# Softmax denominators: full accumulation on the vector engine, a one-row sum matmul, and a DRAM round trip for the reciprocals

A Trainium2 kernel in raw Bass for eight cores, reviewed for correctness before it was run.

## The reference

~~~python
import numpy as np
import jax
import jax.numpy as jnp
def _softmax(x, axis=-1):
    return jax.nn.softmax(x, axis=axis)
def _gelu(x):
    return jax.nn.gelu(x, approximate=True)
def _silu(x):
    return jax.nn.silu(x)
def _sigmoid(x):
    return jax.nn.sigmoid(x)
def _layernorm(x, axis=-1, eps=1e-5):
    m = jnp.mean(x, axis=axis, keepdims=True)
    v = jnp.var(x, axis=axis, keepdims=True)
    return (x - m) / jnp.sqrt(v + eps)
def _scatter_add(tgt, idx, src, axis=0):
    return tgt.at[idx].add(src)
def _segment_sum(src, seg, n):
    return jax.ops.segment_sum(src, seg, n)
kernel_name = 'mk_seq_postln_d1_jaxref_4096_18357c'
def setup_inputs(seed: int = 0):
    np.random.seed(seed)
    _w = jnp.asarray
    def _L0_attn_setup():
        import jax, jax.numpy as jnp
        import numpy as np
        NUM_HEADS = 32
        NUM_KV_HEADS = 8
        HEAD_DIM = 128
        HIDDEN = 4096
        BLOCK_SIZE = 16
        NUM_BLOCKS = 512
        BLOCKS_PER_REQ = 256
        B, S = (1, 2048)
        ROPE_BASE = 10000.0
        def _rope_cos_sin(seq_len, dim, dtype):
            inv_freq = 1.0 / ROPE_BASE ** (jnp.arange(0, dim, 2, dtype=jnp.float32) / dim)
            t = jnp.arange(seq_len, dtype=jnp.float32)
            freqs = jnp.outer(t, inv_freq)
            emb = jnp.concatenate([freqs, freqs], -1)
            return (jnp.cos(emb).astype(dtype), jnp.sin(emb).astype(dtype))
        def _rotate_half(x):
            d = x.shape[-1] // 2
            return jnp.concatenate([-x[..., d:], x[..., :d]], axis=-1)
        key = jax.random.key(seed)
        ks = jax.random.split(key, 6)
        sc = 0.02
        return {'hidden_states': jax.random.normal(ks[0], (B, S, HIDDEN), jnp.float32), 'k_cache': jax.random.normal(ks[1], (NUM_BLOCKS, NUM_KV_HEADS, BLOCK_SIZE, HEAD_DIM), jnp.float32), 'v_cache': jax.random.normal(ks[2], (NUM_BLOCKS, NUM_KV_HEADS, BLOCK_SIZE, HEAD_DIM), jnp.float32), 'Wq': jax.random.normal(ks[3], (HIDDEN, HIDDEN), jnp.float32) * sc, 'Wo': jax.random.normal(ks[4], (HIDDEN, HIDDEN), jnp.float32) * sc, 'block_table': jax.random.randint(ks[5], (BLOCKS_PER_REQ,), 0, NUM_BLOCKS, jnp.int32)}
    _L0_attn_in = _L0_attn_setup()
    def _L0_ffn_setup():
        import jax, jax.numpy as jnp
        import numpy as np
        UNITS = 4096
        INPUT_SIZE = 4096
        COMPRESSED = INPUT_SIZE * UNITS // 8
        key = jax.random.key(seed)
        k1, k2 = jax.random.split(key)
        x = jax.random.normal(k1, (2, 4096, INPUT_SIZE), dtype=jnp.float32)
        kernel = jax.random.randint(k2, (COMPRESSED,), -1, 2, dtype=jnp.int32).astype(jnp.int8)
        return {'x': x, 'kernel': kernel}
    _L0_ffn_in = _L0_ffn_setup()
    _d = {
        "L0_attn_hidden_states": _L0_attn_in["hidden_states"],
        "L0_attn_k_cache": _L0_attn_in["k_cache"],
        "L0_attn_v_cache": _L0_attn_in["v_cache"],
        "L0_attn_Wq": _L0_attn_in["Wq"],
        "L0_attn_Wo": _L0_attn_in["Wo"],
        "L0_attn_block_table": _L0_attn_in["block_table"],
        "L0_ffn_kernel": _L0_ffn_in["kernel"],
    }
    _x0 = _d["L0_attn_hidden_states"]
    _d["L0_attn_hidden_states"] = jax.random.normal(jax.random.fold_in(jax.random.key(seed), 1), (4, 4096, 4096), dtype=_x0.dtype)
    del _x0
    return _d
def reference(L0_attn_hidden_states, L0_attn_k_cache, L0_attn_v_cache, L0_attn_Wq, L0_attn_Wo, L0_attn_block_table, L0_ffn_kernel):
    def _L0_attn_ref(hidden_states, k_cache, v_cache, Wq, Wo, block_table):
        import jax, jax.numpy as jnp
        import numpy as np
        NUM_HEADS = 32
        NUM_KV_HEADS = 8
        HEAD_DIM = 128
        HIDDEN = 4096
        BLOCK_SIZE = 16
        NUM_BLOCKS = 512
        BLOCKS_PER_REQ = 256
        B, S = (1, 2048)
        ROPE_BASE = 10000.0
        def _rope_cos_sin(seq_len, dim, dtype):
            inv_freq = 1.0 / ROPE_BASE ** (jnp.arange(0, dim, 2, dtype=jnp.float32) / dim)
            t = jnp.arange(seq_len, dtype=jnp.float32)
            freqs = jnp.outer(t, inv_freq)
            emb = jnp.concatenate([freqs, freqs], -1)
            return (jnp.cos(emb).astype(dtype), jnp.sin(emb).astype(dtype))
        def _rotate_half(x):
            d = x.shape[-1] // 2
            return jnp.concatenate([-x[..., d:], x[..., :d]], axis=-1)
        Bq, Sq, D = hidden_states.shape
        q = (hidden_states @ Wq.T).reshape(Bq, Sq, NUM_HEADS, HEAD_DIM).transpose(0, 2, 1, 3)
        cos, sin = _rope_cos_sin(Sq, HEAD_DIM, q.dtype)
        q = q * cos[None, None] + _rotate_half(q) * sin[None, None]
        kv_len = BLOCKS_PER_REQ * BLOCK_SIZE
        K = k_cache[block_table].transpose(1, 0, 2, 3).reshape(NUM_KV_HEADS, kv_len, HEAD_DIM)
        V = v_cache[block_table].transpose(1, 0, 2, 3).reshape(NUM_KV_HEADS, kv_len, HEAD_DIM)
        factor = NUM_HEADS // NUM_KV_HEADS
        K = jnp.repeat(K, factor, axis=0)[None]
        V = jnp.repeat(V, factor, axis=0)[None]
        scores = jnp.einsum('bhsd,bhkd->bhsk', q, K) / jnp.sqrt(jnp.asarray(HEAD_DIM, q.dtype))
        attn = jax.nn.softmax(scores, axis=-1)
        ctx = jnp.einsum('bhsk,bhkd->bhsd', attn, V)
        ctx = ctx.transpose(0, 2, 1, 3).reshape(Bq, Sq, D)
        return ctx @ Wo.T
    def _L0_ffn_ref(x, kernel):
        import jax, jax.numpy as jnp
        import numpy as np
        UNITS = 4096
        INPUT_SIZE = 4096
        COMPRESSED = INPUT_SIZE * UNITS // 8
        w = jnp.broadcast_to(kernel[None, :], (8, COMPRESSED))
        w = w.astype(jnp.float32).reshape(INPUT_SIZE, UNITS)
        return x @ w
    x = L0_attn_hidden_states
    x = _layernorm(x + _L0_attn_ref(x, L0_attn_k_cache, L0_attn_v_cache, L0_attn_Wq, L0_attn_Wo, L0_attn_block_table), axis=-1)
    x = _layernorm(x + _L0_ffn_ref(x, L0_ffn_kernel), axis=-1)
    return x
~~~

## The kernel before

This version passed the check below.

~~~python
import contextlib
import numpy as np
import ml_dtypes
import concourse.bass as bass
import concourse.mybir as mybir
from concourse.bass import IndirectOffsetOnAxis
from concourse.bass_utils import run_bass_kernel_spmd
F32 = mybir.dt.float32
BF16 = mybir.dt.bfloat16
I32 = mybir.dt.int32
I8 = mybir.dt.int8
AF = mybir.ActivationFunctionType
ALU = mybir.AluOpType
NCORES = 8
T = 2048
D = 4096
NH = 32
HD = 128
NKV = 8
NBLK, BS, NSEL = 512, 16, 256
HT = T // 2
NSTEP = 16
NU = 32
UNITS = NSTEP * 4 * NU
NROW = T // 128
NG = 4
NOB = 16
SCALE = float(np.float32(1.0) / np.float32(np.sqrt(np.float32(128.0))))
CSHIFT = 10.0
EPS = 1e-5
SEQ = 4096
_NC_CACHE = None
def _host_tables(core):
    inv_freq = (np.float32(1.0) /
                np.power(np.float32(10000.0),
                         np.arange(0, HD, 2, dtype=np.float32) / np.float32(HD)))
    t = np.arange(SEQ, dtype=np.float32)
    freqs = np.outer(t, inv_freq).astype(np.float32)
    emb = np.concatenate([freqs, freqs], -1)
    cos = np.cos(emb).astype(np.float32)
    sin = np.sin(emb).astype(np.float32)
    off = (core % 2) * T
    cosT = np.ascontiguousarray(cos[off:off + T].T)
    sinT = np.ascontiguousarray(sin[off:off + T].T)
    sinT[64:] = -sinT[64:]
    return cosT.astype(ml_dtypes.bfloat16), sinT.astype(ml_dtypes.bfloat16)
def _staged_order():
    pro = ([("x", i) for i in range(4)] + [("wq", 0)] + [("x", i) for i in range(4, 8)]
           + [("wq", 1), ("k", 0), ("wq", 2)])
    heads = [[] for _ in range(64)]
    heads[0] = [("wq", 3), ("wq", 4)]
    heads[1] = [("k", 1), ("wq", 5)]
    heads[2] = [("wq", 6), ("wq", 7)]
    heads[3] = [("wq", 8), ("wq", 9)]
    for hd in range(4, 27):
        if hd % 4 == 1:
            heads[hd].append(("k", hd // 4 + 1))
            continue
        if hd % 4 == 2:
            heads[hd].append(("wq", hd + 5))
        if hd + 6 < 32:
            heads[hd].append(("wq", hd + 6))
    heads[28] = [("x", 8), ("x", 9)]
    heads[29] = [("x", 10), ("x", 11), ("x", 12)]
    heads[30] = [("x", 13), ("x", 14), ("x", 15), ("k", 8)]
    for hd in range(32, 64):
        heads[hd].append(("wo", hd - 32))
        if hd % 4 == 1 and hd // 4 + 1 < NSTEP:
            heads[hd].append(("k", hd // 4 + 1))
    return pro, heads
PRO, HEADS = _staged_order()
ITEM = {it: k for k, it in enumerate(PRO + [it for one in HEADS for it in one])}
STAGED = {}
_seen = [0, 0]
for _it, _k in ITEM.items():
    _seen[_k % 2] += 32 if _it[0] == "k" else 16
    STAGED[_it] = _seen[_k % 2]
def _moved(it):
    return 16 * (ITEM[it] // 2 + 1)
def _proj(u):
    if u >= 0 and u % NU == 1:
        u += 1
    if u < 992:
        return min(2048, 96 + 2 * (u + 1) + min(96, max(0, u - 31)))
    if u < 1024:
        return 2048 + 3 * (u - 991)
    return min(4096, 2144 + 2 * (u - 1023))
ROTATE = {}
for _u in range(UNITS):
    for _t in range(_proj(_u - 1) // 32, _proj(_u) // 32):
        ROTATE.setdefault(_u + 1, []).append(_t)
NPE = 28
NV = NPE // 2
def _free(u):
    hd, j = divmod(u, NU)
    if j >= NPE:
        return "p_sum", 2 * (hd + 1)
    return "v_acc", NV * hd + max(1, j // 2)
def _sum_bank(hd, half):
    if hd == 63:
        return 7 - half
    return 7 - (_proj((hd + 1) * NU + (5, 7)[half] - 1) // 32) % 2
def _std(row, second):
    if row < 12:
        return 2 * row + second + 1
    return 24 + 4 * ((row - 12) // 2) + 2 * second + row % 2 + 1
class _Mem:
    pass
SEMS = (
    "d_const", "d_stg0", "d_stg1", "d_tr0", "d_tr1", "d_v0", "d_v1", "d_cs",
    "d_wst0", "d_wst1", "d_wl0", "d_wl1", "d_wos", "d_wb0", "d_wb1", "d_cx0", "d_cx1",
    "d_ct0", "d_ct1", "d_ct2", "d_ct3", "d_z0", "d_z1", "d_xs0", "d_xs1", "d_y0", "d_y1",
    "d_fk",
    "p_a", "p_s", "p_ctx", "p_sum", "p_w", "p_f",
    "a_e", "a_cx", "a_sq", "a_std",
    "v_idx", "v_ro", "v_q", "v_acc", "v_rec", "v_cx", "v_w", "v_l", "v_p1", "v_fold", "v_f", "v_p4",
    "v_y",
)
def sync_program(e, m):
    def slot(it):
        return m.stg[ITEM[it] % 2]
    def transpose(it, out):
        e.wait_ge(m.d_stg[ITEM[it] % 2], STAGED[it])
        e.dma_start(out=out, in_=slot(it), transpose=True).then_inc(m.d_tr[ITEM[it] % 2], 16)
    def x_block(i):
        if i == 8:
            e.wait_ge(m.p_a, 64)
        o = (i % 8) * 128
        transpose(("x", i), m.xT.rearrange("p (c t) -> p c t", t=HT)[:, :, o:o + 128])
    def wq_block(n):
        if n >= 2:
            e.wait_ge(m.p_a, 2 * n - 2)
            e.wait_ge(m.d_wst[n % 2], 16 * min(n // 2, 16))
        if n < 32:
            transpose(("wq", n), m.wqT[n % 2].rearrange("p (c o) -> p c o", o=128))
        else:
            e.dma_start(out=m.wqT[n % 2], in_=m.wqTs[n - 32, :, :]).then_inc(m.d_wl[n % 2], 16)
    def wq_store(n):
        e.wait_ge(m.d_tr[ITEM["wq", n] % 2], _moved(("wq", n)))
        e.dma_start(out=m.wqTs[n, :, :], in_=m.wqT[n % 2]).then_inc(m.d_wst[n % 2], 16)
    def k_block(s):
        if s >= 2:
            e.wait_ge(m.p_s, 128 * (s - 1))
        transpose(("k", s), m.K[s % 2].rearrange("p (c q) -> p c q", q=128))
    def wo_block(i):
        if i:
            e.wait_ge(m.d_wos, 16 * i)
        transpose(("wo", i), m.wor.rearrange("p (c o) -> p c o", o=128))
    def wo_store(i):
        e.wait_ge(m.d_tr[ITEM["wo", i] % 2], _moved(("wo", i)))
        e.dma_start(out=m.woTs[i, :, :], in_=m.wor).then_inc(m.d_wos, 16)
    def cx_store(hd):
        s, h = divmod(hd, 4)
        head = (s % 8) * 4 + h
        t0 = (s // 8) * HT
        e.wait_ge(m.v_cx, hd + 1)
        e.dma_start(out=m.ctx_s[head, :, t0:t0 + HT], in_=m.ctxn[hd % 2]
                    ).then_inc(m.d_cx[hd % 2], 16)
    def tables(half):
        if half:
            e.wait_ge(m.v_ro, 64)
        t0 = half * HT
        e.dma_start(out=m.cos, in_=m.cos_in[:, t0:t0 + HT]).then_inc(m.d_cs, 16)
        e.dma_start(out=m.sin, in_=m.sin_in[:, t0:t0 + HT]).then_inc(m.d_cs, 16)
    def wo_load(blk):
        if blk < 2:
            e.wait_ge(m.p_a, 128)
        else:
            e.wait_ge(m.p_w, 4 * (blk - 1))
        if blk < NOB:
            e.wait_ge(m.d_wos, 16 * (2 * blk + 2))
        b = blk % NOB
        for h in range(2):
            e.dma_start(out=m.woT[blk % 2][:, h * 4096:(h + 1) * 4096],
                        in_=m.woTs[2 * b + h, :, :]).then_inc(m.d_wb[blk % 2], 16)
    def cx_load(row):
        g, r = divmod(row, 4)
        if g:
            e.wait_ge(m.p_w, ((g - 1) * NOB + NOB - 1) * 4 + r + 1)
        for k in range(2):
            e.wait_ge(m.d_cx[k], 16 * (16 if row < 8 else 32))
        e.dma_start(out=m.ctxT[r].rearrange("p (h t) -> p h t", t=128),
                    in_=m.ctx_s[:, :, row * 128:(row + 1) * 128].rearrange("h d t -> d h t")
                    ).then_inc(m.d_ct[r], 16)
    def x_load(row):
        if row < 2:
            e.wait_ge(m.p_sum, 128)
            e.wait_ge(m.v_cx, 64)
            for k in range(2):
                e.wait_ge(m.d_cx[k], 16 * 32)
        else:
            e.wait_ge(m.d_y[row % 2], 16 * (row // 2))
        e.dma_start(out=m.z[row % 2], in_=m.x_in[row * 128:(row + 1) * 128, :]
                    ).then_inc(m.d_z[row % 2], 16)
    def xs_transpose(row):
        e.wait_ge(m.v_fold, row + 1)
        if row >= 2:
            e.wait_ge(m.p_f, 2 * (row - 2) + 2)
        e.dma_start(out=m.xsT[row % 2].rearrange("p (c t) -> p c t", t=128),
                    in_=m.xsb[row % 2], transpose=True).then_inc(m.d_xs[row % 2], 16)
    def y_store(row):
        e.wait_ge(m.v_y, row + 1)
        e.dma_start(out=m.y_out[row * 128:(row + 1) * 128, :], in_=m.z[row % 2]
                    ).then_inc(m.d_y[row % 2], 16)
    e.dma_start(out=m.idx[:, :], in_=m.bt_in.rearrange("(b p) -> p b", p=128),
                allow_slow_non_contiguous=True).then_inc(m.d_const, 16)
    e.dma_start(out=m.ones[:, :], in_=m.ones_c).then_inc(m.d_const, 16)
    e.dma_start(out=m.onesb[:, :], in_=m.onesb_c).then_inc(m.d_const, 16)
    e.dma_start(out=m.konst[:, :], in_=m.konst_c).then_inc(m.d_const, 16)
    tables(0)
    for i in range(4):
        x_block(i)
    wq_block(0)
    for i in range(4, 8):
        x_block(i)
    wq_block(1)
    k_block(0)
    wq_store(0)
    wq_block(2)
    wq_store(1)
    wq_store(2)
    for hd in range(64):
        if hd < 28 and hd != 2:
            n = hd + 3 if hd == 0 else hd + 3 if hd == 1 else hd + 4
            wq_block(n)
            wq_store(n)
        if hd == 2:
            wq_block(5)
            wq_store(5)
        if hd in (28, 29):
            wq_block(hd + 4)
        if hd == 32:
            wq_block(34)
        if hd == 29:
            for i in range(8, 11):
                x_block(i)
            tables(1)
        if hd == 30:
            x_block(12)
            x_block(13)
        if hd:
            cx_store(hd - 1)
        if hd == 2:
            wq_block(6)
            wq_store(6)
        if hd == 29:
            x_block(11)
        if hd == 30:
            x_block(14)
            x_block(15)
        if 32 <= hd < 61:
            wq_block(hd + 3)
        if hd == 30:
            k_block(8)
        elif hd % 4 == 1 and hd // 4 + 1 < NSTEP and hd != 29:
            k_block(hd // 4 + 1)
        if hd >= 32:
            if hd > 32:
                wo_store(hd - 33)
            wo_block(hd - 32)
        if hd == 62:
            wo_load(0)
            wo_load(1)
            for row in range(4):
                cx_load(row)
    wo_store(31)
    cx_store(63)
    for g in range(NG):
        for b in range(NOB):
            if g and b % 3 == 1 and b < 12:
                xs_transpose((g - 1) * 4 + b // 3)
            if g and b % 3 == 1 and 4 <= b <= 13:
                y_store((g - 1) * 4 + b // 3 - 1)
            if b == 14:
                x_load(g * 4)
            if g and b in (2, 5, 8):
                x_load((g - 1) * 4 + b // 3 + 1)
            if g * NOB + b + 2 < NG * NOB:
                wo_load(g * NOB + b + 2)
            if b == NOB - 1 and g + 1 < NG:
                for r in range(4):
                    cx_load((g + 1) * 4 + r)
    for row in (12, 14):
        if row == 14:
            x_load(14)
        x_load(row + 1)
        xs_transpose(row)
        xs_transpose(row + 1)
        y_store(row)
        y_store(row + 1)
    e.wait_ge(m.d_y[0], 16 * 8)
    e.wait_ge(m.d_y[1], 16 * 8)
def gpsimd_program(e, m):
    def stage(it):
        k = ITEM[it]
        kind, i = it
        if k >= 2:
            e.wait_ge(m.d_tr[k % 2], 16 * (k // 2))
        if kind != "k":
            src = {"x": m.x_in, "wq": m.wq_in, "wo": m.wo_in}[kind]
            e.dma_start(out=m.stg[k % 2], in_=src[i * 128:(i + 1) * 128, :]
                        ).then_inc(m.d_stg[k % 2], 16)
            return
        hk = i % NKV
        if i == 0:
            e.wait_ge(m.v_idx, 16)
        for b in range(2):
            e.indirect_dma_start(m.stg[k % 2][:, b * 2048:(b + 1) * 2048], None,
                                 m.kc_in.rearrange("b h r d -> (b h) (r d)"),
                                 IndirectOffsetOnAxis(m.idxh[:, b * 8 + hk:b * 8 + hk + 1], 0)
                                 ).then_inc(m.d_stg[k % 2], 16)
        if i >= 2:
            e.wait_ge(m.p_ctx, 128 * (i - 1))
        for b in range(2):
            e.indirect_dma_start(m.V[i % 2][:, b * 2048:(b + 1) * 2048], None,
                                 m.vc_in.rearrange("b h r d -> (b h) (r d)"),
                                 IndirectOffsetOnAxis(m.idxh[:, b * 8 + hk:b * 8 + hk + 1], 0)
                                 ).then_inc(m.d_v[i % 2], 16)
    for it in PRO:
        stage(it)
    for one in HEADS:
        for it in one:
            stage(it)
    e.wait_ge(m.p_ctx, UNITS)
    for c in range(4):
        e.dma_start(out=m.fw[:, c * 4096:(c + 1) * 4096],
                    in_=m.fk_in[c * 128:(c + 1) * 128, :]).then_inc(m.d_fk, 16)
def tensor_program(e, m):
    PA = m.PA
    in_bank = {6: None, 7: None}
    sums_in = {6: 0, 7: 0}
    sums = 0
    def bank(b, n=512):
        return PA[:, b * 512:b * 512 + n]
    def project(k):
        a, c = divmod(k, 32)
        n, tt = divmod(a, 2)
        b = 6 + a % 2
        if c == 0:
            if tt == 0:
                if n < 32:
                    e.wait_ge(m.d_tr[ITEM["wq", n] % 2], _moved(("wq", n)))
                else:
                    e.wait_ge(m.d_wl[n % 2], 16 * ((n - 32) // 2 + 1))
            if n % 32 == 0:
                x0 = n // 4 + tt * 4
                for x in range(x0, x0 + 4):
                    e.wait_ge(m.d_tr[ITEM["x", x] % 2], _moved(("x", x)))
            if a >= 2:
                e.wait_ge(m.v_ro, a - 1)
            if sums_in[b]:
                e.wait_ge(m.v_rec, sums_in[b])
            in_bank[b] = a
        mm = e.matmul(bank(b), m.wqT[n % 2][:, c * 128:(c + 1) * 128],
                      m.xT[:, c * HT + tt * 512:c * HT + tt * 512 + 512],
                      start=(c == 0), stop=(c == 31))
        if c == 31:
            mm.then_inc(m.p_a, 1)
    def scores(u):
        s = u // 128
        hd, j = divmod(u, NU)
        if u % 128 == 0:
            e.wait_ge(m.d_tr[ITEM["k", s] % 2], _moved(("k", s)))
        if j == 0:
            e.wait_ge(m.v_q, 2 * hd + 2)
        if u >= 2:
            e.wait_ge(m.a_e, u - 1)
        kc = m.K[s % 2][:, j * 128:(j + 1) * 128]
        b = (u % 2) * 2
        q = m.qT[:, (hd % 4) * HT:(hd % 4 + 1) * HT]
        e.matmul(bank(b), kc, q[:, 0:512], start=True, stop=True)
        e.matmul(bank(b + 1), kc, q[:, 512:HT], start=True, stop=True
                 ).then_inc(m.p_s, 1)
    def context(u):
        s = u // 128
        hd, j = divmod(u, NU)
        if u % 128 == 0:
            e.wait_ge(m.d_v[s % 2], 32 * (s // 2 + 1))
        e.wait_ge(m.a_e, u + 1)
        if j == 0 and hd:
            e.wait_ge(m.a_cx, hd)
        vc = m.V[s % 2][:, j * 128:(j + 1) * 128]
        E = m.E[u % 14]
        e.matmul(bank(4), vc, E[:, 0:512], start=(j == 0), stop=(j == 31))
        e.matmul(bank(5), vc, E[:, 512:1024], start=(j == 0), stop=(j == 31)
                 ).then_inc(m.p_ctx, 1)
    def head_sums(hd, half):
        nonlocal sums
        b = _sum_bank(hd, half)
        e.wait_ge(m.v_acc, NV * (hd + 1))
        if in_bank[b] is not None:
            e.wait_ge(m.v_ro, in_bank[b] + 1)
        if sums_in[b]:
            e.wait_ge(m.v_rec, sums_in[b])
        sums += 1
        sums_in[b] = sums
        o = half * 512
        e.matmul(bank(b), m.ones[:, :], m.acc[:, o:o + 512], start=True, stop=False)
        for j in range(NPE, NU):
            mm = e.matmul(bank(b), m.onesb[:, :], m.E[(hd * NU + j) % 14][:, o:o + 512],
                          start=False, stop=(j == NU - 1))
        mm.then_inc(m.p_sum, 1)
    def out_tile(g, b, r):
        w = (g * NOB + b) * 4 + r
        blk = g * NOB + b
        if w == 0:
            e.wait_ge(m.a_e, UNITS)
        if r == 0:
            e.wait_ge(m.d_wb[blk % 2], 32 * (blk // 2 + 1))
        if b == 0:
            e.wait_ge(m.d_ct[r], 16 * (g + 1))
        if w >= 4:
            e.wait_ge(m.v_w, w - 3)
        wo = m.woT[blk % 2].rearrange("p (h c o) -> p c h o", h=2, o=128)
        for c in range(NH):
            mm = e.matmul(bank(w % 4, 256), m.ctxT[r][:, c * 128:(c + 1) * 128], wo[:, c, :, :],
                          start=(c == 0), stop=(c == NH - 1))
        mm.then_inc(m.p_w, 1)
    def ffn(row, half):
        if half == 0:
            e.wait_ge(m.d_xs[row % 2], 16 * (row // 2 + 1))
            if row == 0:
                e.wait_ge(m.d_fk, 64)
                e.wait_ge(m.a_cx, 64)
                e.wait_ge(m.v_rec, 128)
        if row or half:
            e.wait_ge(m.v_f, 2 * row + half)
        xs = m.xsT[row % 2]
        for ic in range(4):
            for nn in range(4):
                o = ic * 4096 + half * 2048 + nn * 512
                mm = e.matmul(bank(4 + nn), xs[:, ic * 128:(ic + 1) * 128], m.fw[:, o:o + 512],
                              start=(ic == 0), stop=(ic == 3))
        mm.then_inc(m.p_f, 1)
    for k in range(_proj(-1)):
        project(k)
    e.wait_ge(m.d_const, 64)
    scores(0)
    for u in range(UNITS):
        hd, j = divmod(u, NU)
        if u + 1 < UNITS:
            scores(u + 1)
        if j == 0 and hd:
            context(u - 1)
        elif j == 2:
            context(u - 2)
            context(u - 1)
        elif j >= 3:
            context(u - 1)
        if hd and j in (5, 7):
            head_sums(hd - 1, j // 7)
        for k in range(_proj(u - 1), _proj(u)):
            project(k)
    context(UNITS - 1)
    head_sums(63, 0)
    head_sums(63, 1)
    for g in range(NG):
        for b in range(NOB):
            for r in range(4):
                out_tile(g, b, r)
                if g and b % 3 == 2 and b <= 11 and r == 1:
                    ffn((g - 1) * 4 + b // 3, 0)
                if g and b % 3 == 0 and 3 <= b <= 12 and r == 0:
                    ffn((g - 1) * 4 + b // 3 - 1, 1)
    for row in (12, 14):
        for k in range(2):
            ffn(row + k, 0)
            ffn(row + k, 1)
def scalar_program(e, m):
    PA = m.PA
    def evacuate(hd):
        e.wait_ge(m.p_ctx, NU * (hd + 1))
        if hd:
            e.wait_ge(m.v_cx, hd)
        e.copy(m.cxf, PA[:, 2048:3072]).then_inc(m.a_cx, 1)
    def deviation(row, second):
        st = m.stat[row % 2]
        e.wait_ge(m.v_p4 if second else m.v_p1, row + 1)
        e.activation(m.attnb[row % 8], m.z[row % 2], AF.Square, st[:, 2:3], 1.0,
                     accum_out=st[:, 3:4]).then_inc(m.a_sq, 1)
        e.wait_ge(m.a_sq, _std(row, second))
        e.activation(st[:, 4:5], st[:, 3:4], AF.Sqrt, m.konst[:, 1:2], 1.0 / D
                     ).then_inc(m.a_std, 1)
    e.wait_ge(m.d_const, 64)
    for u in range(UNITS):
        hd, j = divmod(u, NU)
        e.wait_ge(m.p_s, u + 1)
        if u >= 14:
            e.wait_ge(m.p_ctx, u - 13)
            taker, count = _free(u - 14)
            if taker == "p_sum":
                e.wait_ge(m.p_sum, count)
            else:
                e.wait_ge(m.v_acc, count)
        b = (u % 2) * 1024
        e.activation(m.E[u % 14], PA[:, b:b + 1024], AF.Exp, m.konst[:, 0:1], SCALE
                     ).then_inc(m.a_e, 1)
        if j == 1 and hd:
            evacuate(hd - 1)
    evacuate(63)
    for row in range(12):
        deviation(row, 0)
        deviation(row, 1)
    for row in (12, 14):
        deviation(row, 0)
        deviation(row + 1, 0)
        deviation(row, 1)
        deviation(row + 1, 1)
def vector_program(e, m):
    PA = m.PA
    steps = 0
    def rotate(a):
        b = 6 + a % 2
        t0 = (a % 2) * 512
        ps = PA[:, b * 512:b * 512 + 512]
        e.wait_ge(m.d_cs, 32 * (a // 64 + 1))
        e.wait_ge(m.p_a, a + 1)
        if a:
            e.wait_ge(m.v_q, a)
        e.tensor_mul(m.t1[0:64, :], ps[64:128, :], m.sin[64:128, t0:t0 + 512])
        e.tensor_mul(m.t1[64:128, :], ps[0:64, :], m.sin[0:64, t0:t0 + 512])
        e.tensor_mul(m.t2, ps, m.cos[:, t0:t0 + 512]).then_inc(m.v_ro, 1)
        n = a // 2
        o = (n % 4) * HT + t0
        if n >= 4 and t0 == 0:
            e.wait_ge(m.p_s, NU * (n - 3))
        e.wait_ge(m.v_ro, a + 1)
        e.tensor_add(m.qT[:, o:o + 512], m.t1, m.t2).then_inc(m.v_q, 1)
    def add_pair(hd, g):
        E = m.E2[(hd * 16 + g) % 7]
        e.wait_ge(m.a_e, hd * NU + 2 * g + 2)
        if g == 1:
            if hd:
                e.wait_ge(m.v_acc, NV * hd)
            e.tensor_add(m.acc2, m.E2[(hd * 16) % 7], E).then_inc(m.v_acc, 1)
        else:
            e.wait_ge(m.v_acc, NV * hd + g - 1)
            e.tensor_add(m.acc2, m.acc2, E).then_inc(m.v_acc, 1)
    def halves(hd):
        if hd:
            e.wait_ge(m.p_sum, 2 * hd)
        e.wait_ge(m.v_acc, NV * hd + NV - 1)
        e.tensor_add(m.acc, m.acc2[:, 0:1024], m.acc2[:, 1024:2048]).then_inc(m.v_acc, 1)
    def normalize(hd):
        e.wait_ge(m.a_cx, hd + 1)
        e.wait_ge(m.v_rec, 2 * (hd + 1))
        if hd >= 2:
            e.wait_ge(m.d_cx[hd % 2], 16 * (hd // 2))
        e.tensor_mul(m.ctxn[hd % 2], m.cxf, m.rcp).then_inc(m.v_cx, 1)
    def invert(hd, half):
        b = _sum_bank(hd, half)
        e.wait_ge(m.p_sum, 2 * hd + half + 1)
        e.reciprocal(m.rcp[:, half * 512:(half + 1) * 512], PA[:, b * 512:b * 512 + 512]
                     ).then_inc(m.v_rec, 1)
    def step():
        nonlocal steps
        steps += 1
        return steps
    def out_tile(g, b, r):
        w = (g * NOB + b) * 4 + r
        row = g * 4 + r
        e.wait_ge(m.p_w, w + 1)
        if b == 0 and row >= 8:
            e.wait_ge(m.a_std, _std(row - 8, 1))
        e.tensor_copy(m.attnb[row % 8][:, b * 256:(b + 1) * 256],
                      PA[:, (w % 4) * 512:(w % 4) * 512 + 256]).then_inc(m.v_w, 1)
    def add_rows(row):
        st, z = m.stat[row % 2], m.z[row % 2]
        e.wait_ge(m.d_z[row % 2], 16 * (row // 2 + 1))
        e.wait_ge(m.v_w, ((row // 4) * NOB + NOB - 1) * 4 + row % 4 + 1)
        e.scalar_tensor_tensor(z, z, 1.0, m.attnb[row % 8], ALU.mult, ALU.add,
                               accum_out=st[:, 0:1]).then_inc(m.v_l, 1)
        e.wait_ge(m.v_l, step())
        e.tensor_scalar_mul(st[:, 2:3], st[:, 0:1], -1.0 / D).then_inc(m.v_p1, 1)
    def scale_rows(row, second, sem):
        st, z = m.stat[row % 2], m.z[row % 2]
        e.wait_ge(m.a_std, _std(row, second))
        e.reciprocal(st[:, 5:6], st[:, 4:5]).then_inc(m.v_l, 1)
        e.wait_ge(m.v_l, step())
        e.tensor_scalar(z, z, st[:, 2:3], st[:, 5:6], op0=ALU.add, op1=ALU.mult
                        ).then_inc(sem, 1)
    def fold(row):
        z = m.z[row % 2]
        scale_rows(row, 0, m.v_l)
        e.wait_ge(m.v_l, step())
        e.tensor_add(m.f1, z[:, 0:2048], z[:, 2048:4096]).then_inc(m.v_l, 1)
        e.wait_ge(m.v_l, step())
        e.tensor_add(m.f1[:, 0:1024], m.f1[:, 0:1024], m.f1[:, 1024:2048]).then_inc(m.v_l, 1)
        e.wait_ge(m.v_l, step())
        if row >= 2:
            e.wait_ge(m.d_xs[row % 2], 16 * (row // 2))
        e.tensor_add(m.xsb[row % 2], m.f1[:, 0:512], m.f1[:, 512:1024]).then_inc(m.v_fold, 1)
    def add_ffn(row, half):
        st, z = m.stat[row % 2], m.z[row % 2]
        zh = z[:, half * 2048:(half + 1) * 2048]
        e.wait_ge(m.p_f, 2 * row + half + 1)
        e.scalar_tensor_tensor(zh, zh, 1.0, PA[:, 2048:4096], ALU.mult, ALU.add,
                               accum_out=st[:, half:half + 1]).then_inc(m.v_f, 1)
        if half:
            e.wait_ge(m.v_f, 2 * row + 2)
            e.tensor_scalar(st[:, 2:3], st[:, 0:1], st[:, 1:2], -1.0 / D, op0=ALU.add,
                            op1=ALU.mult).then_inc(m.v_p4, 1)
    e.wait_ge(m.d_const, 64)
    for b in range(2):
        for hk in range(NKV):
            e.tensor_scalar(m.idxh[:, b * 8 + hk:b * 8 + hk + 1], m.idx[:, b:b + 1], 8, hk,
                            op0=ALU.mult, op1=ALU.add).then_inc(m.v_idx, 1)
    for a in range(3):
        rotate(a)
    for u in range(UNITS):
        hd, j = divmod(u, NU)
        if j % 2 and 3 <= j < NPE:
            add_pair(hd, j // 2)
        if j == NPE:
            halves(hd)
        for a in ROTATE.get(u, ()):
            rotate(a)
        if hd and j in (5, 7):
            invert(hd - 1, j // 7)
        if hd and j == 9:
            normalize(hd - 1)
    invert(63, 0)
    invert(63, 1)
    normalize(63)
    for g in range(NG):
        for b in range(NOB):
            for r in range(4):
                if g == 0 and b == 0 and r == 0:
                    e.wait_ge(m.v_acc, NV * 64)
                if g == 1 and b == 0 and r == 0:
                    for k in range(2):
                        e.wait_ge(m.d_tr[k], 16 * ((len(ITEM) + 1 - k) // 2))
                out_tile(g, b, r)
                if not g:
                    continue
                row = (g - 1) * 4 + b // 3
                if b % 3 == 1 and r == 0 and 4 <= b <= 13:
                    scale_rows(row - 1, 1, m.v_y)
                if b % 3 == 0 and r == 1 and 3 <= b <= 12:
                    add_ffn(row - 1, 1)
                if b % 3 == 0 and r == 1 and b <= 9:
                    add_rows(row)
                if b % 3 == 1 and r == 0 and b <= 10:
                    fold(row)
                if b % 3 == 2 and r == 2 and b <= 11:
                    add_ffn(row, 0)
    for row in (12, 14):
        add_rows(row)
        add_rows(row + 1)
        fold(row)
        fold(row + 1)
        add_ffn(row, 0)
        add_ffn(row, 1)
        add_ffn(row + 1, 0)
        add_ffn(row + 1, 1)
        scale_rows(row, 1, m.v_y)
        scale_rows(row + 1, 1, m.v_y)
def build_nc():
    nc = bass.Bass("TRN2", target_bir_lowering=False)
    m = _Mem()
    def dram(name, shape, dtype, kind="Internal"):
        return nc.dram_tensor(name, shape, dtype, kind=kind).ap()
    m.x_in = dram("x_in", [T, D], F32, "ExternalInput")
    m.wq_in = dram("wq_in", [D, D], F32, "ExternalInput")
    m.wo_in = dram("wo_in", [D, D], F32, "ExternalInput")
    m.kc_in = dram("kc_in", [NBLK, NKV, BS, HD], F32, "ExternalInput")
    m.vc_in = dram("vc_in", [NBLK, NKV, BS, HD], F32, "ExternalInput")
    m.bt_in = dram("bt_in", [NSEL], I32, "ExternalInput")
    m.fk_in = dram("fk_in", [512, D], I8, "ExternalInput")
    m.cos_in = dram("cos_in", [HD, T], BF16, "ExternalInput")
    m.sin_in = dram("sin_in", [HD, T], BF16, "ExternalInput")
    m.y_out = dram("y_out", [T, D], F32, "ExternalOutput")
    m.wqTs = dram("wqT_s", [32, 128, 4096], BF16)
    m.woTs = dram("woT_s", [32, 128, 4096], BF16)
    m.ctx_s = dram("ctx_s", [NH, HD, T], BF16)
    m.ones_c = nc.inline_tensor(np.ones((128, 128), dtype=np.float32), name="ones_c").ap()
    m.onesb_c = nc.inline_tensor(np.ones((128, 128), dtype=ml_dtypes.bfloat16), name="onesb_c").ap()
    m.konst_c = nc.inline_tensor(
        np.tile(np.array([[-CSHIFT, EPS, 0.0, 0.0]], dtype=np.float32), (128, 1)),
        name="konst_c").ap()
    base = (nc.sbuf_base + 63) // 64 * 64
    def at(name, off, cols, dtype):
        return nc.alloc_sbuf_tensor_at(name, [128, cols], dtype, offset=base + off)[:, :]
    m.xT = at("xT", 0, 32768, BF16)
    m.qT = at("qT", 65536, 4096, BF16)
    m.E2 = [at(f"E{k}", 73728 + 4096 * k if k < 6 else 176128, 2048, BF16) for k in range(7)]
    m.E = [m.E2[k // 2][:, k % 2 * 1024:(k % 2 + 1) * 1024] for k in range(14)]
    m.K = [at(f"K{k}", 98304 + 8192 * k, 4096, BF16) for k in range(2)]
    m.V = [at(f"V{k}", 114688 + 8192 * k, 4096, BF16) for k in range(2)]
    m.wqT = [at(f"wqT{k}", 131072 + 8192 * k, 4096, BF16) for k in range(2)]
    m.stg = [at(f"stg{k}", 147456 + 8192 * k, 4096, BF16) for k in range(2)]
    m.acc2 = at("acc2", 163840, 2048, F32)
    m.acc = at("acc", 172032, 1024, F32)
    m.rcp = at("rcp", 180224, 1024, F32)
    m.cxf = at("cxf", 184320, 1024, F32)
    m.ctxn = [at(f"ctxn{k}", 188416 + 2048 * k, 1024, BF16) for k in range(2)]
    m.t1 = at("ta", 192512, 512, F32)
    m.t2 = at("tb", 194560, 512, F32)
    m.cos = at("cos", 196608, 1024, BF16)
    m.sin = at("sin", 198656, 1024, BF16)
    m.wor = at("wor", 200704, 4096, BF16)
    m.woT = [at(f"woT{k}", 16384 * k, 8192, BF16) for k in range(2)]
    m.ctxT = [at(f"ctxT{k}", 32768 + 8192 * k, 4096, BF16) for k in range(4)]
    m.fw = at("fw", 98304, 16384, BF16)
    m.attnb = [at(f"attnb{k}", (65536 if k < 4 else 98304) + 8192 * k, 4096, BF16)
               for k in range(8)]
    m.z = [at(f"z{k}", 163840 + 16384 * k, 4096, F32) for k in range(2)]
    m.f1 = at("fold", 196608, 2048, F32)
    m.xsb = [at(f"xsb{k}", 204800 + 1024 * k, 512, BF16) for k in range(2)]
    m.xsT = [at(f"xsT{k}", 206848 + 1024 * k, 512, BF16) for k in range(2)]
    m.idx = nc.alloc_sbuf_tensor_at("idx", [128, 2], I32, offset=base + 208896)
    m.idxh = nc.alloc_sbuf_tensor_at("idxh", [128, 16], I32, offset=base + 208960)
    m.ones = nc.alloc_sbuf_tensor_at("ones", [128, 128], F32, offset=base + 209024)
    m.konst = nc.alloc_sbuf_tensor_at("konst", [128, 4], F32, offset=base + 209536)
    m.onesb = nc.alloc_sbuf_tensor_at("onesb", [128, 128], BF16, offset=base + 209600)
    m.stat = [nc.alloc_sbuf_tensor_at(f"stat{k}", [128, 8], F32, offset=base + 209856 + 32 * k)
              for k in range(2)]
    m.PA = nc.alloc_psum_tensor("PA", [128, 4096], F32)
    with contextlib.ExitStack() as es:
        s = {name: es.enter_context(nc.semaphore(name)) for name in SEMS}
        m.d_const, m.d_cs, m.d_wos, m.d_fk = s["d_const"], s["d_cs"], s["d_wos"], s["d_fk"]
        m.d_stg = [s["d_stg0"], s["d_stg1"]]
        m.d_tr = [s["d_tr0"], s["d_tr1"]]
        m.d_v = [s["d_v0"], s["d_v1"]]
        m.d_wst = [s["d_wst0"], s["d_wst1"]]
        m.d_wl = [s["d_wl0"], s["d_wl1"]]
        m.d_wb = [s["d_wb0"], s["d_wb1"]]
        m.d_cx = [s["d_cx0"], s["d_cx1"]]
        m.d_ct = [s["d_ct0"], s["d_ct1"], s["d_ct2"], s["d_ct3"]]
        m.d_z = [s["d_z0"], s["d_z1"]]
        m.d_xs = [s["d_xs0"], s["d_xs1"]]
        m.d_y = [s["d_y0"], s["d_y1"]]
        m.p_a, m.p_s, m.p_ctx = s["p_a"], s["p_s"], s["p_ctx"]
        m.p_sum, m.p_w, m.p_f = s["p_sum"], s["p_w"], s["p_f"]
        m.a_e, m.a_cx, m.a_sq, m.a_std = s["a_e"], s["a_cx"], s["a_sq"], s["a_std"]
        m.v_idx, m.v_ro, m.v_acc = s["v_idx"], s["v_ro"], s["v_acc"]
        m.v_rec, m.v_w, m.v_l, m.v_p1 = s["v_rec"], s["v_w"], s["v_l"], s["v_p1"]
        m.v_fold, m.v_f, m.v_p4, m.v_y = s["v_fold"], s["v_f"], s["v_p4"], s["v_y"]
        m.v_q, m.v_cx = s["v_q"], s["v_cx"]
        with nc.Block() as block:
            @block.sync
            def _(e):
                sync_program(e, m)
            @block.gpsimd
            def _(e):
                gpsimd_program(e, m)
            @block.tensor
            def _(e):
                tensor_program(e, m)
            @block.vector
            def _(e):
                vector_program(e, m)
            @block.scalar
            def _(e):
                scalar_program(e, m)
    return nc
def _get_nc():
    global _NC_CACHE
    if _NC_CACHE is None:
        _NC_CACHE = build_nc()
    return _NC_CACHE
def kernel(L0_attn_hidden_states, L0_attn_k_cache, L0_attn_v_cache,
           L0_attn_Wq, L0_attn_Wo, L0_attn_block_table, L0_ffn_kernel):
    x = np.ascontiguousarray(np.asarray(L0_attn_hidden_states, dtype=np.float32)
                             .reshape(16384, D))
    wq = np.ascontiguousarray(np.asarray(L0_attn_Wq, dtype=np.float32))
    wo = np.ascontiguousarray(np.asarray(L0_attn_Wo, dtype=np.float32))
    kc = np.ascontiguousarray(np.asarray(L0_attn_k_cache, dtype=np.float32))
    vc = np.ascontiguousarray(np.asarray(L0_attn_v_cache, dtype=np.float32))
    bt = np.ascontiguousarray(np.asarray(L0_attn_block_table, dtype=np.int32))
    fk = np.ascontiguousarray(np.asarray(L0_ffn_kernel, dtype=np.int8).reshape(512, D))
    nc = _get_nc()
    in_maps = []
    for c in range(NCORES):
        cosT, sinT = _host_tables(c)
        in_maps.append({
            "x_in": np.ascontiguousarray(x[c * T:(c + 1) * T]),
            "wq_in": wq, "wo_in": wo, "kc_in": kc, "vc_in": vc,
            "bt_in": bt, "fk_in": fk,
            "cos_in": cosT, "sin_in": sinT,
        })
    res = run_bass_kernel_spmd(nc, in_maps, core_ids=list(range(NCORES)))
    out = np.concatenate([np.asarray(r["y_out"]) for r in res.results], axis=0)
    return out.reshape(4, 4096, 4096)
if __name__ == "__main__":
    build_nc()
    print("build ok")
~~~

## The change

The change takes the softmax denominator work off TensorE and most of the reciprocal work off VectorE. VectorE now adds all 32 exponential blocks of a head. One matmul against a single column of ones gives a `[1, 512]` row of sums per half. ScalarE copies the rows to SBUF and sends them through DRAM as a `[128, 8]` tile, so that the reciprocal runs on 8 elements per partition. It then broadcasts the inverses back to all partitions for `normalize`.

~~~diff
--- before.py
+++ after.py
@@ -88,19 +88,16 @@
 ROTATE = {}
 for _u in range(UNITS):
     for _t in range(_proj(_u - 1) // 32, _proj(_u) // 32):
         ROTATE.setdefault(_u + 1, []).append(_t)
-NPE = 28
-NV = NPE // 2
-def _free(u):
+NV = 16
+def _added(u):
     hd, j = divmod(u, NU)
-    if j >= NPE:
-        return "p_sum", 2 * (hd + 1)
-    return "v_acc", NV * hd + max(1, j // 2)
+    return NV * hd + max(1, j // 2)
 def _sum_bank(hd, half):
     if hd == 63:
         return 7 - half
-    return 7 - (_proj((hd + 1) * NU + (5, 7)[half] - 1) // 32) % 2
+    return 7 - (_proj((hd + 1) * NU + (9, 11)[half] - 1) // 32) % 2
 def _std(row, second):
     if row < 12:
         return 2 * row + second + 1
     return 24 + 4 * ((row - 12) // 2) + 2 * second + row % 2 + 1
@@ -109,11 +106,11 @@
 SEMS = (
     "d_const", "d_stg0", "d_stg1", "d_tr0", "d_tr1", "d_v0", "d_v1", "d_cs",
     "d_wst0", "d_wst1", "d_wl0", "d_wl1", "d_wos", "d_wb0", "d_wb1", "d_cx0", "d_cx1",
     "d_ct0", "d_ct1", "d_ct2", "d_ct3", "d_z0", "d_z1", "d_xs0", "d_xs1", "d_y0", "d_y1",
-    "d_fk",
+    "d_fk", "d_r0", "d_r1", "d_r2", "d_r3",
     "p_a", "p_s", "p_ctx", "p_sum", "p_w", "p_f",
-    "a_e", "a_cx", "a_sq", "a_std",
+    "a_e", "a_cx", "a_sr", "a_sq", "a_std",
     "v_idx", "v_ro", "v_q", "v_acc", "v_rec", "v_cx", "v_w", "v_l", "v_p1", "v_fold", "v_f", "v_p4",
     "v_y",
 )
 def sync_program(e, m):
@@ -204,9 +201,8 @@
                     ).then_inc(m.d_y[row % 2], 16)
     e.dma_start(out=m.idx[:, :], in_=m.bt_in.rearrange("(b p) -> p b", p=128),
                 allow_slow_non_contiguous=True).then_inc(m.d_const, 16)
     e.dma_start(out=m.ones[:, :], in_=m.ones_c).then_inc(m.d_const, 16)
-    e.dma_start(out=m.onesb[:, :], in_=m.onesb_c).then_inc(m.d_const, 16)
     e.dma_start(out=m.konst[:, :], in_=m.konst_c).then_inc(m.d_const, 16)
     tables(0)
     for i in range(4):
         x_block(i)
@@ -348,9 +344,9 @@
                     e.wait_ge(m.d_tr[ITEM["x", x] % 2], _moved(("x", x)))
             if a >= 2:
                 e.wait_ge(m.v_ro, a - 1)
             if sums_in[b]:
-                e.wait_ge(m.v_rec, sums_in[b])
+                e.wait_ge(m.a_sr, sums_in[b])
             in_bank[b] = a
         mm = e.matmul(bank(b), m.wqT[n % 2][:, c * 128:(c + 1) * 128],
                       m.xT[:, c * HT + tt * 512:c * HT + tt * 512 + 512],
                       start=(c == 0), stop=(c == 31))
@@ -390,17 +386,14 @@
         e.wait_ge(m.v_acc, NV * (hd + 1))
         if in_bank[b] is not None:
             e.wait_ge(m.v_ro, in_bank[b] + 1)
         if sums_in[b]:
-            e.wait_ge(m.v_rec, sums_in[b])
+            e.wait_ge(m.a_sr, sums_in[b])
         sums += 1
         sums_in[b] = sums
         o = half * 512
-        e.matmul(bank(b), m.ones[:, :], m.acc[:, o:o + 512], start=True, stop=False)
-        for j in range(NPE, NU):
-            mm = e.matmul(bank(b), m.onesb[:, :], m.E[(hd * NU + j) % 14][:, o:o + 512],
-                          start=False, stop=(j == NU - 1))
-        mm.then_inc(m.p_sum, 1)
+        e.matmul(bank(b)[0:1, :], m.ones[:, 0:1], m.acc[:, o:o + 512], start=True, stop=True
+                 ).then_inc(m.p_sum, 1)
     def out_tile(g, b, r):
         w = (g * NOB + b) * 4 + r
         blk = g * NOB + b
         if w == 0:
@@ -421,9 +414,9 @@
             e.wait_ge(m.d_xs[row % 2], 16 * (row // 2 + 1))
             if row == 0:
                 e.wait_ge(m.d_fk, 64)
                 e.wait_ge(m.a_cx, 64)
-                e.wait_ge(m.v_rec, 128)
+                e.wait_ge(m.a_sr, 128)
         if row or half:
             e.wait_ge(m.v_f, 2 * row + half)
         xs = m.xsT[row % 2]
         for ic in range(4):
@@ -433,9 +426,9 @@
                               start=(ic == 0), stop=(ic == 3))
         mm.then_inc(m.p_f, 1)
     for k in range(_proj(-1)):
         project(k)
-    e.wait_ge(m.d_const, 64)
+    e.wait_ge(m.d_const, 48)
     scores(0)
     for u in range(UNITS):
         hd, j = divmod(u, NU)
         if u + 1 < UNITS:
@@ -446,10 +439,10 @@
             context(u - 2)
             context(u - 1)
         elif j >= 3:
             context(u - 1)
-        if hd and j in (5, 7):
-            head_sums(hd - 1, j // 7)
+        if hd and j in (9, 11):
+            head_sums(hd - 1, j // 11)
         for k in range(_proj(u - 1), _proj(u)):
             project(k)
     context(UNITS - 1)
     head_sums(63, 0)
@@ -472,33 +465,69 @@
         e.wait_ge(m.p_ctx, NU * (hd + 1))
         if hd:
             e.wait_ge(m.v_cx, hd)
         e.copy(m.cxf, PA[:, 2048:3072]).then_inc(m.a_cx, 1)
+    def sums_row(hd, half):
+        b = _sum_bank(hd, half)
+        e.wait_ge(m.p_sum, 2 * hd + half + 1)
+        if hd:
+            e.wait_ge(m.v_cx, hd)
+        e.copy(m.rcp[0:1, half * 512:(half + 1) * 512], PA[0:1, b * 512:b * 512 + 512]
+               ).then_inc(m.a_sr, 1)
+    def row_out(hd):
+        e.wait_ge(m.a_sr, 2 * hd + 2)
+        e.dma_start(out=m.sum_s[hd % 2:hd % 2 + 1, :], in_=m.rcp[0:1, :]).then_inc(m.d_r0, 16)
+    def row_in(hd):
+        e.wait_ge(m.d_r0, 16 * (hd + 1))
+        e.dma_start(out=m.scol[:, :], in_=m.sum_s[hd % 2, :].rearrange("(p i) -> p i", i=8)
+                    ).then_inc(m.d_r1, 16)
+    def inverse_out(hd):
+        e.wait_ge(m.v_rec, hd + 1)
+        e.dma_start(out=m.inv_s[hd % 2, :].rearrange("(p i) -> p i", i=8), in_=m.rcol[:, :]
+                    ).then_inc(m.d_r2, 16)
+    def inverse_in(hd):
+        e.wait_ge(m.d_r2, 16 * (hd + 1))
+        e.dma_start(out=m.rcp, in_=m.inv_s[hd % 2, :].partition_broadcast(128)
+                    ).then_inc(m.d_r3, 16)
     def deviation(row, second):
         st = m.stat[row % 2]
         e.wait_ge(m.v_p4 if second else m.v_p1, row + 1)
         e.activation(m.attnb[row % 8], m.z[row % 2], AF.Square, st[:, 2:3], 1.0,
                      accum_out=st[:, 3:4]).then_inc(m.a_sq, 1)
         e.wait_ge(m.a_sq, _std(row, second))
         e.activation(st[:, 4:5], st[:, 3:4], AF.Sqrt, m.konst[:, 1:2], 1.0 / D
                      ).then_inc(m.a_std, 1)
-    e.wait_ge(m.d_const, 64)
+    e.wait_ge(m.d_const, 48)
     for u in range(UNITS):
         hd, j = divmod(u, NU)
         e.wait_ge(m.p_s, u + 1)
         if u >= 14:
             e.wait_ge(m.p_ctx, u - 13)
-            taker, count = _free(u - 14)
-            if taker == "p_sum":
-                e.wait_ge(m.p_sum, count)
-            else:
-                e.wait_ge(m.v_acc, count)
+            e.wait_ge(m.v_acc, _added(u - 14))
         b = (u % 2) * 1024
         e.activation(m.E[u % 14], PA[:, b:b + 1024], AF.Exp, m.konst[:, 0:1], SCALE
                      ).then_inc(m.a_e, 1)
-        if j == 1 and hd:
+        if not hd:
+            continue
+        if j == 1:
             evacuate(hd - 1)
+        if j in (10, 12):
+            sums_row(hd - 1, j // 12)
+        if j == 13:
+            row_out(hd - 1)
+        if j == 15:
+            row_in(hd - 1)
+        if j == 20:
+            inverse_out(hd - 1)
+        if j == 23:
+            inverse_in(hd - 1)
     evacuate(63)
+    sums_row(63, 0)
+    sums_row(63, 1)
+    row_out(63)
+    row_in(63)
+    inverse_out(63)
+    inverse_in(63)
     for row in range(12):
         deviation(row, 0)
         deviation(row, 1)
     for row in (12, 14):
@@ -542,17 +571,17 @@
         e.wait_ge(m.v_acc, NV * hd + NV - 1)
         e.tensor_add(m.acc, m.acc2[:, 0:1024], m.acc2[:, 1024:2048]).then_inc(m.v_acc, 1)
     def normalize(hd):
         e.wait_ge(m.a_cx, hd + 1)
-        e.wait_ge(m.v_rec, 2 * (hd + 1))
+        e.wait_ge(m.d_r3, 16 * (hd + 1))
         if hd >= 2:
             e.wait_ge(m.d_cx[hd % 2], 16 * (hd // 2))
         e.tensor_mul(m.ctxn[hd % 2], m.cxf, m.rcp).then_inc(m.v_cx, 1)
-    def invert(hd, half):
-        b = _sum_bank(hd, half)
-        e.wait_ge(m.p_sum, 2 * hd + half + 1)
-        e.reciprocal(m.rcp[:, half * 512:(half + 1) * 512], PA[:, b * 512:b * 512 + 512]
-                     ).then_inc(m.v_rec, 1)
+    def invert(hd):
+        e.wait_ge(m.d_r1, 16 * (hd + 1))
+        if hd:
+            e.wait_ge(m.d_r2, 16 * hd)
+        e.reciprocal(m.rcol[:, :], m.scol[:, :]).then_inc(m.v_rec, 1)
     def step():
         nonlocal steps
         steps += 1
         return steps
@@ -599,29 +628,28 @@
         if half:
             e.wait_ge(m.v_f, 2 * row + 2)
             e.tensor_scalar(st[:, 2:3], st[:, 0:1], st[:, 1:2], -1.0 / D, op0=ALU.add,
                             op1=ALU.mult).then_inc(m.v_p4, 1)
-    e.wait_ge(m.d_const, 64)
+    e.wait_ge(m.d_const, 48)
     for b in range(2):
         for hk in range(NKV):
             e.tensor_scalar(m.idxh[:, b * 8 + hk:b * 8 + hk + 1], m.idx[:, b:b + 1], 8, hk,
                             op0=ALU.mult, op1=ALU.add).then_inc(m.v_idx, 1)
     for a in range(3):
         rotate(a)
     for u in range(UNITS):
         hd, j = divmod(u, NU)
-        if j % 2 and 3 <= j < NPE:
+        if j % 2 and j >= 3:
             add_pair(hd, j // 2)
-        if j == NPE:
+        if j == 31:
             halves(hd)
         for a in ROTATE.get(u, ()):
             rotate(a)
-        if hd and j in (5, 7):
-            invert(hd - 1, j // 7)
-        if hd and j == 9:
+        if hd and j == 17:
+            invert(hd - 1)
+        if hd and j == 25:
             normalize(hd - 1)
-    invert(63, 0)
-    invert(63, 1)
+    invert(63)
     normalize(63)
     for g in range(NG):
         for b in range(NOB):
             for r in range(4):
@@ -672,10 +700,11 @@
     m.y_out = dram("y_out", [T, D], F32, "ExternalOutput")
     m.wqTs = dram("wqT_s", [32, 128, 4096], BF16)
     m.woTs = dram("woT_s", [32, 128, 4096], BF16)
     m.ctx_s = dram("ctx_s", [NH, HD, T], BF16)
-    m.ones_c = nc.inline_tensor(np.ones((128, 128), dtype=np.float32), name="ones_c").ap()
-    m.onesb_c = nc.inline_tensor(np.ones((128, 128), dtype=ml_dtypes.bfloat16), name="onesb_c").ap()
+    m.sum_s = dram("sum_s", [2, HT], F32)
+    m.inv_s = dram("inv_s", [2, HT], F32)
+    m.ones_c = nc.inline_tensor(np.ones((128, 1), dtype=np.float32), name="ones_c").ap()
     m.konst_c = nc.inline_tensor(
         np.tile(np.array([[-CSHIFT, EPS, 0.0, 0.0]], dtype=np.float32), (128, 1)),
         name="konst_c").ap()
     base = (nc.sbuf_base + 63) // 64 * 64
@@ -709,12 +738,13 @@
     m.xsb = [at(f"xsb{k}", 204800 + 1024 * k, 512, BF16) for k in range(2)]
     m.xsT = [at(f"xsT{k}", 206848 + 1024 * k, 512, BF16) for k in range(2)]
     m.idx = nc.alloc_sbuf_tensor_at("idx", [128, 2], I32, offset=base + 208896)
     m.idxh = nc.alloc_sbuf_tensor_at("idxh", [128, 16], I32, offset=base + 208960)
-    m.ones = nc.alloc_sbuf_tensor_at("ones", [128, 128], F32, offset=base + 209024)
-    m.konst = nc.alloc_sbuf_tensor_at("konst", [128, 4], F32, offset=base + 209536)
-    m.onesb = nc.alloc_sbuf_tensor_at("onesb", [128, 128], BF16, offset=base + 209600)
-    m.stat = [nc.alloc_sbuf_tensor_at(f"stat{k}", [128, 8], F32, offset=base + 209856 + 32 * k)
+    m.ones = nc.alloc_sbuf_tensor_at("ones", [128, 1], F32, offset=base + 209024)
+    m.konst = nc.alloc_sbuf_tensor_at("konst", [128, 4], F32, offset=base + 209088)
+    m.scol = nc.alloc_sbuf_tensor_at("scol", [128, 8], F32, offset=base + 209152)
+    m.rcol = nc.alloc_sbuf_tensor_at("rcol", [128, 8], F32, offset=base + 209184)
+    m.stat = [nc.alloc_sbuf_tensor_at(f"stat{k}", [128, 8], F32, offset=base + 209216 + 32 * k)
               for k in range(2)]
     m.PA = nc.alloc_psum_tensor("PA", [128, 4096], F32)
     with contextlib.ExitStack() as es:
         s = {name: es.enter_context(nc.semaphore(name)) for name in SEMS}
@@ -735,9 +765,10 @@
         m.a_e, m.a_cx, m.a_sq, m.a_std = s["a_e"], s["a_cx"], s["a_sq"], s["a_std"]
         m.v_idx, m.v_ro, m.v_acc = s["v_idx"], s["v_ro"], s["v_acc"]
         m.v_rec, m.v_w, m.v_l, m.v_p1 = s["v_rec"], s["v_w"], s["v_l"], s["v_p1"]
         m.v_fold, m.v_f, m.v_p4, m.v_y = s["v_fold"], s["v_f"], s["v_p4"], s["v_y"]
-        m.v_q, m.v_cx = s["v_q"], s["v_cx"]
+        m.v_q, m.v_cx, m.a_sr = s["v_q"], s["v_cx"], s["a_sr"]
+        m.d_r0, m.d_r1, m.d_r2, m.d_r3 = s["d_r0"], s["d_r1"], s["d_r2"], s["d_r3"]
         with nc.Block() as block:
             @block.sync
             def _(e):
                 sync_program(e, m)
~~~

## The check

The check is the build for the chip, then a run in the instruction-level simulator with its race detector on. The run must end, and the outputs must be finite and agree with the reference within bounds. The ways it can end:

A. it passes
B. a data race: two accesses to the same memory (SBUF, PSUM or DRAM) that nothing orders, a PSUM bank conflict among them
C. a semaphore race: a wait that different increments can meet, or an increment or clear that is not ordered with a wait and can change what the wait sees
D. deadlock or hang: instructions wait on each other for ever, whether the build finds the cycle, the simulator stops, or the run times out
E. NaN or inf turns up in an output or on the way
F. wrong values: finite, but they differ from the reference by more than the check allows
G. a read of memory that was never written or still holds another tile's data, or an access out of bounds
H. the build refuses the kernel: no space, an operand or instruction that the hardware rules do not allow, or a check of the builder such as low-precision accumulation
I. the chip stops the program with an error

## The review, before the run

**Accumulation counts.** `add_pair` runs at j = 3, 5, …, 31, which is 15 increments, and `halves` at j = 31 adds one, so `NV = 16` is right. Before pair g the count is 16·hd + g − 1, which is what `add_pair` waits for. `halves` waits for 16·hd + 15. `_added` gives 1 for j = 0..3 and j//2 afterwards, which matches the add that consumes each E slot. PE reads of E are still covered by `p_ctx >= u-13`. `acc` is protected by `p_sum >= 2*hd`, and `acc2` by `v_acc >= NV*hd`.

**PSUM banks 6 and 7.** `_sum_bank` uses offsets 9 and 11, the same as the call sites, and evaluates `_proj(u-1)`, so the sum goes to the bank that the current projection does not use.
- For head 0, `_proj(40)=187` gives tile 5 and bank 6. `_proj(42)=193` gives tile 6 and bank 7.
- Tile 6 starts at u = 42 in bank 6 and waits `a_sr >= 1`. ScalarE supplies that at u = 42, because `scores(42)` was issued at u = 41.
- The second sum waits for `rotate(5)` at vector step 43. That step needs exp(43), whose scores PE issues at u = 42 ahead of the projections. There is no cycle.
- When both halves share a bank (heads 28, 29, 62), the second waits on `a_sr`.
- `ffn` waits for 128 `a_sr` increments, and 64 heads times 2 give 128.

**`rcp`, the most shared buffer.** ScalarE writes row 0 only after `v_cx >= hd`, so the previous `normalize` has read it. `row_out` waits for both copies. `row_in` waits on `d_r0` on the same engine that later issues `inverse_in`, so the broadcast cannot overwrite a row still being read. `normalize` waits on `d_r3`.

**Small buffers and DRAM.** `scol` is rewritten only after ScalarE saw `v_rec` for the previous head. `rcol` is protected by `d_r2 >= 16*hd`. Reuse of a `sum_s` slot follows `d_r1` → `v_rec` → ScalarE. Reuse of an `inv_s` slot follows `d_r3` → `v_cx` → ScalarE. Each of `d_r0`–`d_r3` has at most one DMA in flight before its waiter has passed.

**Order across engines within a head.** The sequence is PE sums at j = 9 and 11, ScalarE copies at 10 and 12, `row_out` at 13, `row_in` at 15, VectorE `invert` at 17, `inverse_out` at 20, `inverse_in` at 23, and `normalize` at 25. Each wait points to an earlier step. exp(23) needs only the adds up to j = 9.

**The sync queue deserves the least trust.** `cx_store(hd-1)` now blocks until about j = 25 instead of j = 9, with weight transposes queued behind it.
- `wq_block(6)` follows `cx_store(1)`, at about u = 89, and is first needed at u = 106.
- In steady state `wq` n is issued at sync iteration n − 4, ahead of that iteration's store, and is needed at head n − 3.
- From head 32, `wq_block(hd+3)` is released at head hd, j = 25, and is needed at head hd+1, j = 16.
- `x_block(14)` and `x_block(15)` follow about u = 985 and are needed at u = 1002.
- `k_block(s)` comes at head 4s−3, except `k_block(0)` before the loop and `k_block(8)` at head 30, and is needed at head 4s.

All have slack, so this can cost time but not a deadlock.

**End of the loop.** `evacuate(63)`, the two `sums_row` calls and the four DMAs match VectorE's `invert(63)` and `normalize(63)`. `z[1]` covers `rcp`, and `x_load` waits `v_cx >= 64`, which follows every use of it. `attnb` over E is covered by `v_acc >= NV*64` and the PE semaphore.

**Layout and build.**
- `(p i)` with i = 8 is used in both directions, so column order is preserved.
- The constants are now three DMAs, and every wait is 48.
- `ones`, `konst`, `scol`, `rcol` and `stat` do not overlap and end at 209280.
- No use of `onesb`, `NPE` or `_free` remains.
- The `[0:1]` output is a legal fp32 matmul with its own start and stop. ScalarE reads only partition 0.
- DMAs from ScalarE are HWDGE with no cast. Plain copies beside transposes are allowed, as the Trainium skill's "DMA: Bandwidth & Descriptors" states.

**Numerics.** Sums stay in fp32, and the result differs from the old one only in the order of additions.

Chances: A 87%, B 4%, C 1%, D 3%, E 1%, F 1%, G 1%, H 2%, I 0%.

Forecast: A.

## The result

The version passed the check. It also gave the right result on a Trainium2 chip.

## Why

The simulator run with its race detector was clean and the chip gave the right result. No run with a wait removed is shown, so the slips named below are read from the code and were not run.

**Banks 6 and 7.** The reader of the sums in them moved from VectorE's reciprocal to ScalarE's copy, so the release moved to `a_sr`. `project` and `head_sums` wait `e.wait_ge(m.a_sr, sums_in[b])`, and `ffn` waits for 128, which is 64 heads times two copies.

`v_rec` now rises once per head and ends at 64. Had `ffn` kept `e.wait_ge(m.v_rec, 128)`, PE would have waited for ever.

Had `project` kept `v_rec`, it would have hung earlier. PE starts tile 6 in bank 6 at u = 42 and would wait there for `invert(0)`. That needs `row_in(0)`, which ScalarE reaches after exp(47). The scores for 47 are issued by PE at u = 46, later in its own stream.

**The bank choice.** The call sites moved to j = 9 and 11, and `_sum_bank` moved with them. With the old pair (5, 7), head 0's second half would have evaluated `_proj(38)` = 181, tile 5, and chosen bank 6. At u = 43 bank 6 holds tile 6, which began at u = 42 and is unfinished. The wait `e.wait_ge(m.v_ro, in_bank[b] + 1)` would then ask for tile 6's rotation while its remaining matmuls stood behind it on PE.

In most heads the two halves share one bank. In heads 3 to 29 it is bank 7: for head 3, `_proj(136)` = 466 and `_proj(138)` = 470 are both tile 14. The second matmul then waits at j = 11 for `a_sr` of the first copy, which ScalarE makes at j = 10. The scores for j = 10 were issued at PE trip j = 9, so there is no cycle.

**`rcp`.** One buffer holds the raw sums in row 0 and later the broadcast inverses. Four orderings protect it:
- `sums_row` waits `v_cx >= hd`, so the previous `normalize` has read it.
- `row_out` waits for both copies.
- `row_in` waits on `d_r0` before the same engine issues `inverse_in`.
- `normalize` waits on `d_r3`.

The `v_cx` wait in `sums_row` repeats one that ScalarE has already passed: `evacuate` for the same head makes the same `e.wait_ge(m.v_cx, hd)` at j = 1, ahead of both copies. Taking it out of `sums_row` alone would leave that order in place.

**The four DMAs.** Each of `d_r0` to `d_r3` has one DMA in flight, so a full multiple of 16 cannot be met by a later transfer. `scol` is refilled only after ScalarE has seen `v_rec` for the previous head. `rcol` is guarded by `e.wait_ge(m.d_r2, 16 * hd)`. The DRAM slots are reused two heads later: `sum_s` after ScalarE has seen `v_rec`, and `inv_s` after it has seen `v_cx`, which `normalize` raises only past its `d_r3` wait.

**Counts and layout.** Fifteen pair adds and one `halves` make `NV = 16`. `_added` gives the add that consumes each E block, and contexts still hold the slot through `p_ctx`. The constants are three DMAs, and all three waits say 48; one left at 64 would hang. `(p i)` with `i=8` is used both ways, so columns return in order.

**Sync queue.** `cx_store(hd - 1)` now waits until VectorE's j = 25. Traced loads behind it keep slack: `wq_block(6)` is freed near u = 89 and first needed at u = 106.

No timing is shown, so whether the change is faster is not settled. The clean race detector covers the whole program and does not show that every wait is needed.

## On a chip

ScalarE's row copies have to be kept apart from PE's writes in banks 6 and 7, since the Trainium skill's "PSUM — Partial Sum Buffer" says the hardware raises a collision error instead of arbitrating. In the code the `p_sum` and `a_sr` waits order the two, and the chip run, which is shown, gave the right result.

## The review in hindsight

The forecast was right. The deciding step was to follow head 0 through `_sum_bank`, the tile-6 `a_sr` wait and the four DMA waits with real trip numbers. That showed each of these waits pointing to a step that its supplier can reach without the waiter going on.

One statement was wrong in extent: "When both halves share a bank (heads 28, 29, 62), the second waits on `a_sr`." Those heads are where the projection count is capped, but sharing is the usual case. Between two calls the count rises by about 4 of the 32 steps in a tile, so both calls normally fall in the same tile. Head 3 gives 466 and 470, both tile 14. By `_sum_bank`, only heads 0, 1, 2, 30 and 63 use two banks. Evaluating `_sum_bank` for one head from 3 to 27 would have shown it. The conclusion stood, because `if sums_in[b]:` with the `a_sr` wait does not depend on how often banks are shared. The new PE wait on ScalarE therefore occurs in almost every head, which the review did not say.

## What to carry to other kernels

When the reader of a shared PSUM bank moves to another engine, find every wait that released the bank through the old reader's semaphore, and recount how high the old semaphore now rises. When a call moves to another trip of a schedule, move every table that predicts state at that trip, and evaluate it for a middle trip as well as the first and last. For a buffer that holds two kinds of data in turn, name the wait for each handover, DMA reads included.
